# A change to a kernel

A Trainium2 kernel in raw Bass. Each change is traced through the code before it is run; then its result is given, and at the end why.

## The inputs

The reference program's inputs, by name, type and shape:

~~~text
L0_attn_x: float32 [8, 512, 128]
L0_attn_qkv_w: float32 [384, 128]
L0_attn_out_w: float32 [128, 128]
L0_attn_hex_w: float32 [6, 128]
L0_attn_hamming_lambda_logit: float32 []
L0_attn_q6_w: float32 [6, 128]
L0_attn_transforms: float32 [7, 6, 6]
L0_attn_transform_weights: float32 [16, 7]
L0_attn_scale_logit: float32 []
L0_attn_sips_alpha: float32 [1]
L0_attn_sips_beta: float32 [1]
L0_ffn_W_r: float32 [128, 128]
L0_ffn_W_k: float32 [128, 128]
L0_ffn_W_v: float32 [128, 128]
L0_ffn_mu_r: float32 [128]
L0_ffn_mu_k: float32 [128]
~~~

## The kernel

This version passes the check below. Parts that the changes do not touch are left out, as marked.

~~~python
from contextlib import ExitStack
import concourse.bass as bass
from concourse import mybir
from concourse.alu_op_type import AluOpType as ALU
ACT = mybir.ActivationFunctionType
AX = mybir.AxisListType
F32 = mybir.dt.float32
BF16 = mybir.dt.bfloat16
DVE0_ONES = 1
DVE0_BETA = 6
DVE0_WEIGHTS = 10
DVE0_TWMAX = 12
# ... lines 13 to 18 left out
P = 128
LEVELS = 3
# ... lines 21 to 23 left out
QUADS = 4
PAIRS_PER_QUAD = 5
PAIRS = QUADS * PAIRS_PER_QUAD
LAST_OF_GROUP = [1, 1, 3, 3, 4]
PAIR_BUFFERS = 10
PSUM_PAIRS = 3
BIAS_LAG = 1
# ... lines 31 to 67 stand in the diff
        return self.start(b, act) + self.of(uses[:uses.index(use) + 1], act)
    def before(self, b, use):
        n = self.uses(b).index(use)
        if n:
            last = self.uses(b)[n - 1]
# ... lines 73 to 79 stand in the diff
          alpha, beta, w_r, w_k, w_v, mu_r, mu_k, out):
    B, T, D = x.shape
    H, NT = transform_weights.shape
    NB = hex_w.shape[0]
    HD = D // H
    JB = T // P
    assert D == P and H == 4 * QUADS and JB == 4 and B % 2 == 0
    QK_ROWS = LEVELS * LEVELS * HD
    LAT_ROWS = LEVELS * LEVELS * NB
    SHIFT_ROW = 2 * LAT_ROWS
    BIAS_ROWS = SHIFT_ROW + LEVELS
    HEX_J, HEX_I = 32, 96
    NP = HD * 2
    side_units = Side(B)
    with ExitStack() as ctx:
        def sb(name, shape, dt=F32):
            return ctx.enter_context(nc.sbuf_tensor(name, shape, dt))
        def sem(name):
            return ctx.enter_context(nc.semaphore(name))
        raw = ctx.enter_context(nc.psum_tensor("raw", [P, PSUM_PAIRS, 1024], F32))
        side_bank = ctx.enter_context(nc.psum_tensor("side_bank", [P, 512], F32))
        sums = ctx.enter_context(nc.psum_tensor("sums", [P, 512], F32))
        ident = sb("ident", [P, P])
        wqT = sb("wqT", [P, P])
        wkT = sb("wkT", [P, P])
        wvT = sb("wvT", [P, P])
# ... lines 106 to 109 left out
        w_fT = sb("w_fT", [P, P])
# ... lines 111 to 127 left out
        q_stack = [sb(f"q_stack{n}", [QK_ROWS, H * T], BF16) for n in range(2)]
        k_stack = [sb(f"k_stack{n}", [QK_ROWS, H * T], BF16) for n in range(2)]
        i_stack = [sb(f"i_stack{n}", [BIAS_ROWS, H * T], BF16) for n in range(2)]
        j_stack = [sb(f"j_stack{n}", [BIAS_ROWS, T], BF16) for n in range(2)]
        values = [sb(f"values{n}", [P, JB, H, 32]) for n in range(2)]
# ... lines 133 to 135 left out
        ones = probs[:, 8, 1, :]
        ones_rows = probs[0:H, 7].rearrange("p u i -> p (u i)").bitcast(BF16)[:, 0:LEVELS * T]
# ... lines 138 to 144 stand in the diff
        x_res = sb("x_res", [P, JB, D])
        sums_sb = sb("sums_sb", [P, 2, T])
        den_inv = sb("den_inv", [P, 2, JB, H // 2])
        attnT = sb("attnT", [P, T])
# ... lines 149 to 155 left out
        x1T = sb("x1T", [P, 1 + T])
        gated = sb("gated", [P, JB, D])
# ... lines 158 to 168 stand in the diff
        s_wT = sem("w_transposed")
        s_pool0 = sem("pool_setup")
# ... lines 171 to 177 left out
        bias_ready = sem("bias_ready")
# ... lines 179 to 183 left out
        dve_unit = sem("dve_unit")
        act_unit = sem("act_unit")
        dve_freed = sem("dve_freed")
        act_freed = sem("act_freed")
# ... lines 188 to 196 stand in the diff
        den_done, attn_done = sem("den_done"), sem("attn_done")
        res_done = sem("res_done")
# ... lines 199 to 204 left out
        stored = sem("stored")
# ... lines 206 to 210 left out
        def tail_bank(stage, half):
            s = {"sums_T": 0, "attn_T": 1, "y": 2, "x1_T": 0, "kk": 1, "rr": 2, "kv": 0}[stage]
            return raw[:, s, 512 * half:512 * (half + 1)]
# ... lines 214 to 221 stand in the diff
            quad, p = divmod(t, PAIRS_PER_QUAD)
            if p < 2:
                return [[(4 * quad + r, 0, 0, T)] for r in (2 * p, 2 * p + 1)]
# ... lines 225 to 234 left out
        def stand_alone(eng):
            eng.sem_inc(passed, 1)
        @block.sync
        def _(sp):
# ... lines 239 to 255 left out
            sp.dma_start(mu[:, 1:2], mu_k.rearrange("(p a) -> p a", a=1)).then_inc(s_w_late, 16)
            sp.wait_ge(s_ones_d, 16)
# ... lines 258 to 322 stand in the diff
                load_stack(G, 0, first_g, (0, 4))
                sp.wait_ge(s_consts, 1)
                for n in range(2):
                    sp.dma_start(j_stack[n][SHIFT_ROW:BIAS_ROWS, :], shift_row).then_inc(s_const_rows, 16)
                for kind in (Q, K, G):
# ... lines 328 to 341 stand in the diff
                    store(b - 1)
            def store(n):
# ... lines 344 to 357 stand in the diff
            sp.wait_ge(stored, 16 * (B + 1))
        @block.tensor
        def _(pe):
            def mm(o, lhsT, rhs, start=True, stop=True, **kw):
                return nc.tensor.matmul(o, lhsT, rhs, start=start, stop=stop, **kw)
            def scores(b, par, t):
                first = isinstance(b, int) and b == 0
                if first and t == 0:
                    pe.wait_ge(first_qk, 16 * (STACK_DMAS[Q] + STACK_DMAS[K]))
                elif first and t == PAIRS_PER_QUAD:
                    pe.wait_ge(second_in, 16 * (STACK_DMAS[Q] + STACK_DMAS[K] + STACK_DMAS[G]))
                elif t == (2 * PAIRS_PER_QUAD if first else 0):
                    pe.wait_ge(stack_in[Q], 16 * STACK_DMAS[Q] * (b + 1))
                    pe.wait_ge(stack_in[K], 16 * STACK_DMAS[K] * (b + 1))
                if first and t < PSUM_PAIRS:
                    pe.wait_ge(s_dve0, DVE0_END if t else DVE0_WEIGHTS)
                else:
                    before = t - PSUM_PAIRS if t >= PSUM_PAIRS else \
                        max(o for o in range(PAIRS) if o % PSUM_PAIRS == t) - PAIRS
                    pe.wait_ge(scores_done, PAIRS * b + before + 1)
                for u, bank in enumerate(pair_units(t)):
                    for h, jb, at, n in bank:
                        last = mm(raw[:, t % PSUM_PAIRS, 512 * u + at:512 * u + at + n],
                                  k_stack[par][:, h * T + jb * P:h * T + (jb + 1) * P],
                                  q_stack[par][:, h * T + jb * P:(h + 1) * T])
                last.then_inc(raw_ready, 1)
            def biases(b, par, t):
                first = isinstance(b, int) and b == 0
# ... lines 386 to 398 left out
                last.then_inc(bias_ready, 1)
            def weighted(b, par, t):
                quad, p = divmod(t, PAIRS_PER_QUAD)
# ... lines 402 to 408 stand in the diff
                def head(r, a, z):
                    return pair_probs(first_pair + (r // 2 if p < 4 else 0))[:, r % 2 if p < 4 else r // 2, a:z]
                jb, first, cols_of = [
# ... lines 412 to 414 left out
                for r in range(4):
                    rhs = cols_of(r)
                    last = mm(sums[32 * r:32 * r + 32, first:first + rhs.shape[-1]],
# ... lines 418 to 423 stand in the diff
                return last
            def four_transposes(o, src):
                for n in range(JB):
# ... lines 427 to 452 stand in the diff
                    pe.wait_ge(sums_read, 2 * pv + 1 + k)
                    last = four_transposes(o, lambda n: sums_sb[:, k, n * P:(n + 1) * P])
                elif use == "aT":
                    pe.wait_ge(dve_freed, side_units.through(b, "oT1"))
                    last = four_transposes(o, lambda n: attn[:, n, :])
                elif use == "y":
                    pe.wait_ge(dve_freed, side_units.through(b, "aT"))
# ... lines 460 to 472 left out
                elif use == "kv":
                    pe.wait_ge(kact_done, pv + 1)
                    last = four(o, k_act, w_vT[:])
                last.then_inc(done, 1)
            def values_of(b, par, step):
# ... lines 478 to 496 stand in the diff
                    values_of(b, par, t)
                    if t not in AHEAD_FIRST:
                        ahead()
            def transposed(out, names):
                for n, src in enumerate(names):
# ... lines 502 to 513 stand in the diff
            pe.wait_ge(s_dve0, DVE0_TWT)
            for e in range(NB):
                last = mm(raw[0:NB, 1, 512 + e * H:512 + (e + 1) * H],
# ... lines 517 to 535 stand in the diff
                for n in blocks:
                    last = nc.tensor.transpose(o[:, n * P:(n + 1) * P], src(n), ident[:])
                return last
            pe.wait_ge(sums_read, 2 * B - 1)
            pe.wait_ge(dve_freed, side_units.start(B, False))
            transposes(side_bank, lambda n: sums_sb[:, 0, n * P:(n + 1) * P],
                       range(JB)).then_inc(tail["first_sums_T"], 1)
# ... lines 543 to 578 left out
        def _(act):
            def tanh(b, t):
                act.wait_ge(raw_ready, PAIRS * b + t + 1)
                if not (isinstance(b, int) and b == 0 and t < PAIR_BUFFERS):
                    act.wait_ge(pv_done, PAIRS * b + last_of_group(t) - PAIR_BUFFERS + 1)
                nc.scalar.activation(pair_probs(t), raw[:, t % PSUM_PAIRS, :].rearrange("p (u i) -> p u i", u=2),
                                     ACT.Tanh).then_inc(tanh_done, 1)
            def exp(b, t):
# ... lines 587 to 599 stand in the diff
                elif use == "rr":
                    ins = nc.scalar.activation(r_tanh[:].rearrange("p n c -> p (n c)"), o, ACT.Tanh, scale=0.5)
                ins.then_inc(act_freed, 1)
                if use == "kk":
# ... lines 604 to 634 stand in the diff
            for half, (_, _, cs) in enumerate(HALVES):
                act.wait_ge(tail["attn_T"], half + 1)
                nc.scalar.activation(attnT[:, cs], tail_bank("attn_T", half)[:, cs], ACT.Copy).then_inc(tail["attn_T_out"], 1)
# ... lines 638 to 651 left out
        def _(pool):
# ... lines 653 to 675 left out
            def rest(n, kind):
                pool.wait_ge(hi_done[kind], n + 1)
                nc.gpsimd.tensor_tensor(whole[:, kind, :], feats[:] if kind == J else whole[:, kind, :],
                                        parts[:, kind, 0, :], ALU.subtract).then_inc(rest_done[kind], 1)
            def lo(n, kind):
                pool.wait_ge(mid_done[kind], n + 1)
                nc.gpsimd.tensor_tensor(parts[:, kind, 2, :], whole[:, kind, :], parts[:, kind, 1, :],
                                        ALU.subtract).then_inc(lo_done[kind], 1)
            def inv_std(n, which):
                m = 2 * n + which
                pool.wait_ge(aggr_done, JB * (m + 1))
                stand_alone(pool)
                nc.gpsimd.tensor_scalar(var_eps[:], mean_var[:, :, 1], LN_EPS, None, ALU.add).then_inc(eps_done, 1)
                pool.wait_ge(eps_done, m + 1)
# ... lines 690 to 695 stand in the diff
                pool.wait_ge(centred, m + 1)
                nc.gpsimd.tensor_tensor(dst[:], dst[:], rstd[:].unsqueeze(2).broadcast_to([P, JB, D]),
                                        ALU.mult).then_inc(norm_done, 1)
# ... lines 699 to 722 stand in the diff
            inv_std(B - 2, 1)
            norm(B - 2, 1)
            for after, done, m in (("aggr", "rstd", 2 * B - 2), ("aggr2", "rstd2", 2 * B)):
# ... lines 726 to 733 left out
        def _(dve):
            made = [0]
            def link(ins):
                made[0] += 1
                ins.then_inc(s_dve0, 1)
                dve.wait_ge(s_dve0, made[0])
# ... lines 740 to 742 left out
            def main(b, t):
                dve.wait_ge(bias_ready, PAIRS * b + t + 1)
                dve.wait_ge(tanh_done, PAIRS * b + t + 1)
                o = pair_probs(t)
# ... lines 747 to 759 stand in the diff
                    v.tensor_scalar(whole[:, Q, :], o, cols[:, 2:3], None, ALU.mult).then_inc(dve_freed, 1)
# ... lines 761 to 796 stand in the diff
                v.tensor_tensor(dst, o[:, :, :, 0:HD],
# ... lines 798 to 804 stand in the diff
                else:
# ... lines 806 to 808 left out
            def moments(n, which):
                dve.wait_ge(bn_done, JB * (2 * n + which + 1))
                stand_alone(dve)
# ... lines 812 to 835 stand in the diff
                    if t == VALUES_STEPS[PAIRS // 2 - 1]:
                        sums_out(b, 0)
# ... lines 838 to 844 stand in the diff
                dve.wait_ge(hi_done[kind], 1)
                w = whole[:, kind, :]
                v.tensor_tensor(w, w, parts[:, kind, 0, :], ALU.subtract).then_inc(rest_done[kind], 1)
            def lo_here(kind):
                dve.wait_ge(mid_done[kind], 1)
                v.tensor_tensor(parts[:, kind, 2, :], whole[:, kind, :], parts[:, kind, 1, :],
                                ALU.subtract).then_inc(lo_done[kind], 1)
            parity = [0]
# ... lines 853 to 920 left out
            link(v.tensor_copy(shift_col[:, 1], shift_f[:, 0:1]))
# ... lines 922 to 928 stand in the diff
                    src = w_nat[:, 3, :].rearrange("p (k s r d) -> p k s r d", k=2, s=2, r=4)[:, k, s]
                    dst = wo_perm.rearrange("p (k r s d) -> p k r s d", k=2, s=2, r=4)[:, k, :, s]
# ... lines 931 to 935 left out
            for n, w in enumerate((w_r_mix, w_k_mix)):
                src = raw[:, 2, (n + 1) * P:(n + 2) * P]
                link(v.tensor_scalar(w[0][:], src, mu[:, n:n + 1], None, ALU.mult))
# ... lines 939 to 949 stand in the diff
                return o.rearrange("p (n q m) -> p n q m", n=JB, m=NP)
            def divide(k, bs, o, made, done):
                v.reciprocal(den_inv[:, k, bs], o[:, bs, :, HD]).then_inc(tail["den"], 1)
                dve.wait_ge(tail["den"], made)
                dst = attn[:].rearrange("p n (k q d) -> p n k q d", k=2, d=HD)[:, bs, k]
                v.tensor_tensor(dst, o[:, bs, :, 0:HD],
                                den_inv[:, k, bs].unsqueeze(3).broadcast_to([P, bs.stop - bs.start, H // 2, HD]),
                                ALU.mult).then_inc(tail[done], 1)
# ... lines 958 to 987 left out
            for half, (blocks, bs, cs) in enumerate(HALVES):
                dve.wait_ge(tail["sig"], half + 1)
                dve.wait_ge(tail["kv"], half + 1)
                kv = tail_bank("kv", half).rearrange("p (n c) -> p n c", c=D)
# ... lines 992 to 1020 left out
~~~

## The check

Each version is built for the chip and then run in the instruction-level simulator with its race detector on. The run must end, and the outputs must be finite and agree with the reference within bounds. A version can fail by a data race, a semaphore race, a deadlock, NaN or inf, wrong values, a read of memory that it has not written, or a refusal by the build. The simulator fills memory that was never written with NaN and refuses most reads of bytes that still belong to an earlier tile.

## Change 1, to the kernel above

~~~diff
--- before.py
+++ after.py
@@ -31,37 +31,40 @@
 EXP_LAG = 3
 VALUES_STEPS = [6, 7, 7, 9, 11, 11, 12, 13, 14, 15, 16, 18, 19, 19, 19, 20, 20, 24, 25, 25]
 Q, K, J, G = range(4)
-PREP_UNITS = {0: ["xT"], 1: ["F"], 2: ["q"], 3: ["G"], 5: ["k"], 6: ["v"]}
-POST_UNITS = {4: ["oT0"], 7: ["oT1"], 9: ["aT"], 11: ["y"], 14: ["x1T"], 16: ["kk"], 17: ["rr"], 18: ["kv"]}
+PREP_UNITS = {0: ["xT2"], 2: ["q2"], 3: ["k2"], 5: ["F2"], 12: ["G2"]}
+X_LOAD = 10
+VALUES_UNITS = {7: ["v1"]}
+POST_UNITS = {1: ["oT0"], 6: ["oT1"], 8: ["aT"], 10: ["y"], 14: ["x1T"], 16: ["kk"], 17: ["rr"], 18: ["kv"]}
 AHEAD_FIRST = [2, 3, 4, 7, 9, 18]
-ACT_UNITS = {"F", "kk", "rr"}
-def period_uses(post, prep):
-    uses = []
-    for t in range(PAIRS):
-        uses += PREP_UNITS.get(t, []) if prep else []
-        uses += POST_UNITS.get(t, []) if post else []
-    return uses
+ACT_UNITS = {"F1", "F2", "kk", "rr"}
+FIRST_UNITS = ["xT1", "q1", "k1", "F1", "G1", "v1", "xT2", "q2", "k2", "F2", "G2"]
+def units_at(t, post, prep, values):
+    return (PREP_UNITS.get(t, []) if prep else []) + (VALUES_UNITS.get(t, []) if values else []) \
+        + (POST_UNITS.get(t, []) if post else [])
+def period_uses(post, prep, values):
+    return [use for t in range(PAIRS) for use in units_at(t, post, prep, values)]
 class Side:
     def __init__(self, batches):
         self.last = batches - 1
-        self.prologue = ["xT", "q", "k", "F", "G", "v"]
-        self.first = period_uses(False, True)
-        self.steady = period_uses(True, True)
-        self.end = self.epilogue = period_uses(True, False)
+        self.steady = period_uses(True, True, True)
+        self.special = {-1: FIRST_UNITS, 0: period_uses(False, True, True),
+                        self.last - 1: period_uses(True, False, True), self.last: period_uses(True, False, False),
+                        self.last + 1: period_uses(True, False, False)}
     def uses(self, b):
-        if not isinstance(b, int):
-            return self.steady
-        return {-1: self.prologue, 0: self.first, self.last: self.end,
-                self.last + 1: self.epilogue}.get(b, self.steady)
+        return self.special.get(b, self.steady) if isinstance(b, int) else self.steady
     @staticmethod
     def of(uses, act):
         return sum((u in ACT_UNITS) == act for u in uses)
     def start(self, b, act):
         if isinstance(b, int) and b < 1:
-            return 0 if b < 0 else self.of(self.prologue, act)
-        if isinstance(b, int) and b > self.last:
-            return self.start(self.last, act) + self.of(self.end, act)
-        return (b - 1) * self.of(self.steady, act) + self.of(self.prologue + self.first, act)
+            return 0 if b < 0 else self.of(self.uses(-1), act)
+        if isinstance(b, int) and b >= self.last:
+            return self.start(b - 1, act) + self.of(self.uses(b - 1), act)
+        return (b - 1) * self.of(self.steady, act) + self.of(self.uses(-1) + self.uses(0), act)
+    def made(self, n, use):
+        if use == "v" or isinstance(n, int) and n == 0:
+            return self.through(n - 1, use + "1")
+        return self.through(n - 2, use + "2")
     def through(self, b, use):
         act = use in ACT_UNITS
         uses = self.uses(b)
@@ -73,7 +76,7 @@
             return last in ACT_UNITS, self.through(b, last)
         if isinstance(b, int) and b < 0:
             return None
-        last = (self.uses(b - 1) if isinstance(b, int) else self.steady)[-1]
+        last = self.uses(b - 1 if isinstance(b, int) else b)[-1]
         assert last not in ACT_UNITS
         return False, self.start(b, False)
 def build(nc, x, qkv_w, out_w, hex_w, lam_logit, q6_w, transforms, transform_weights, scale_logit,
@@ -138,7 +141,7 @@
         shift_row = probs[0:1, 6].rearrange("p u i -> p (u i)").bitcast(BF16)[:, 0:LEVELS * T] \
             .rearrange("p (l i) -> p l i", l=LEVELS)
         x_nat = sb("x_nat", [P, JB, D])
-        xT = sb("xT", [P, T])
+        xT = [sb(f"xT{n}", [P, T]) for n in range(2)]
         feats = sb("feats", [P, T])
         whole = sb("whole", [P, 4, T])
         parts = sb("parts", [P, 4, LEVELS, T], BF16)
@@ -158,11 +161,12 @@
         k_act = sb("k_act", [P, T])
         r_tanh = sb("r_tanh", [P, JB, D])
         final = sb("final", [P, JB, D])
-        q_rows = nc.dram_tensor("q_rows", [LEVELS, LEVELS, P, T], BF16, kind="Internal").ap()
-        k_rows = nc.dram_tensor("k_rows", [LEVELS, LEVELS, P, T], BF16, kind="Internal").ap()
-        j_rows = nc.dram_tensor("j_rows", [LEVELS, P, T], BF16, kind="Internal").ap()
-        lattice_i = nc.dram_tensor("lattice_i", [LEVELS, LEVELS, NB * H, T], BF16, kind="Internal").ap()
-        hamming_i = nc.dram_tensor("hamming_i", [LEVELS, LEVELS, NB, T], BF16, kind="Internal").ap()
+        q_rows = [nc.dram_tensor(f"q_rows{n}", [LEVELS, P, T], BF16, kind="Internal").ap() for n in range(2)]
+        k_rows = [nc.dram_tensor(f"k_rows{n}", [2 * LEVELS - 1, P, T], BF16, kind="Internal").ap() for n in range(2)]
+        j_rows = [nc.dram_tensor(f"j_rows{n}", [LEVELS, P, T], BF16, kind="Internal").ap() for n in range(2)]
+        lattice_i = [nc.dram_tensor(f"lattice_i{n}", [LEVELS, NB * H, T], BF16, kind="Internal").ap()
+                     for n in range(2)]
+        hamming_i = [nc.dram_tensor(f"hamming_i{n}", [LEVELS, NB, T], BF16, kind="Internal").ap() for n in range(2)]
         ones_dram = nc.dram_tensor("ones_dram", [H, LEVELS * T], BF16, kind="Internal").ap()
         s_w, s_wf, s_w_late = sem("w_in"), sem("feature_w_in"), sem("late_w_in")
         s_beta, s_small, s_ident, s_zero = sem("beta_in"), sem("small_in"), sem("ident_made"), sem("zeroed")
@@ -188,9 +192,9 @@
         x_in = sem("x_in")
         hi_done, mid_done = [sem(f"hi_done{n}") for n in range(4)], [sem(f"mid_done{n}") for n in range(4)]
         rest_done, lo_done = [sem(f"rest_done{n}") for n in range(4)], [sem(f"lo_done{n}") for n in range(4)]
-        SCR_DMAS = [LEVELS, LEVELS, 1, 2 * LEVELS]
+        SCR_DMAS = [1, 2, 1, 2]
         scr_in = [sem(f"scratch_in{n}") for n in range(4)]
-        STACK_DMAS = [1, 1, 2, 2]
+        STACK_DMAS = [LEVELS, LEVELS, 2, 2 * LEVELS]
         stack_in = [sem(f"stack_in{n}") for n in range(4)]
         first_qk, first_g, second_in = sem("first_qk_in"), sem("first_g_in"), sem("second_in")
         xres_in = sem("xres_in")
@@ -214,8 +218,8 @@
         passed = sem("passed")
         block = ctx.enter_context(nc.Block())
         def side_place(b, use):
-            if isinstance(b, int) and b < 0 and use in ("q", "k"):
-                u = "qk".index(use)
+            if use in ("q1", "k1"):
+                u = "qk".index(use[0])
                 return raw[:, 2, 512 * u:512 * (u + 1)]
             return side_bank[:]
         def pair_units(t):
@@ -258,65 +262,76 @@
             for n in range(2):
                 sp.dma_start(i_stack[n][SHIFT_ROW:BIAS_ROWS, :],
                              ones_dram.rearrange("h (l i) -> l h i", l=LEVELS)).then_inc(s_const_rows, 16)
-            def to_dram(kind):
+            def to_dram(kind, par):
                 done = scr_in[kind]
-                if kind == J:
-                    sp.dma_start(j_rows.rearrange("l p i -> p l i"), parts[:, J]).then_inc(done, 16)
-                    return
-                for copy in range(LEVELS):
-                    if kind == Q:
-                        sp.dma_start(q_rows[copy].rearrange("l p i -> p l i"), parts[:, Q]).then_inc(done, 16)
-                    elif kind == K:
-                        sp.dma_start(k_rows[:, copy].rearrange("l p i -> p l i"), parts[:, K]).then_inc(done, 16)
-                    else:
-                        sp.dma_start(lattice_i[copy].rearrange("l p i -> p l i"),
-                                     parts[0:NB * H, G]).then_inc(done, 16)
-                        sp.dma_start(hamming_i[copy].rearrange("l p i -> p l i"),
-                                     parts[HEX_I:HEX_I + NB, G]).then_inc(done, 16)
+                if kind == Q:
+                    sp.dma_start(q_rows[par].rearrange("l p i -> p l i"), parts[:, Q]).then_inc(done, 16)
+                elif kind == K:
+                    sp.dma_start(k_rows[par][0:LEVELS].rearrange("l p i -> p l i"), parts[:, K]).then_inc(done, 16)
+                    sp.dma_start(k_rows[par][LEVELS:].rearrange("l p i -> p l i"),
+                                 parts[:, K, 0:LEVELS - 1]).then_inc(done, 16)
+                elif kind == J:
+                    sp.dma_start(j_rows[par].rearrange("l p i -> p l i"), parts[:, J]).then_inc(done, 16)
+                else:
+                    sp.dma_start(lattice_i[par].rearrange("l p i -> p l i"), parts[0:NB * H, G]).then_inc(done, 16)
+                    sp.dma_start(hamming_i[par].rearrange("l p i -> p l i"),
+                                 parts[HEX_I:HEX_I + NB, G]).then_inc(done, 16)
             def load_stack(kind, par, ready, heads=(0, H)):
                 first, n = heads[0] * T, (heads[1] - heads[0]) * T
                 if kind in (Q, K):
-                    src = (q_rows if kind == Q else k_rows).rearrange("a b (d h) i -> (a b d) (h i)", h=H)
-                    sp.dma_start((q_stack if kind == Q else k_stack)[par][:, first:first + n],
-                                 src[:, first:first + n]).then_inc(ready, 16)
+                    rows = LEVELS * HD
+                    for copy in range(LEVELS):
+                        levels = q_rows[par] if kind == Q else k_rows[par][copy:copy + LEVELS]
+                        src = levels.rearrange("l (d h) i -> (l d) (h i)", h=H)
+                        sp.dma_start((q_stack if kind == Q else k_stack)[par][copy * rows:(copy + 1) * rows,
+                                                                             first:first + n],
+                                     src[:, first:first + n]).then_inc(ready, 16)
                 if kind == J:
                     for at, row in ((0, 0), (LAT_ROWS, HEX_J)):
                         sp.dma_start(j_stack[par][at:at + LAT_ROWS, :],
-                                     j_rows[:, row:row + LEVELS * NB, :]).then_inc(ready, 16)
+                                     j_rows[par][:, row:row + LEVELS * NB, :]).then_inc(ready, 16)
                 if kind == G:
-                    sp.dma_start(i_stack[par][0:LAT_ROWS, first:first + n],
-                                 lattice_i.rearrange("a l (e h) i -> (a l e) (h i)", h=H)[:, first:first + n]
-                                 ).then_inc(ready, 16)
-                    sp.dma_start(i_stack[par][LAT_ROWS:SHIFT_ROW, first:first + n].rearrange("e (h i) -> e h i", i=T),
-                                 hamming_i.rearrange("a l e i -> (a l e) i").unsqueeze(1)
-                                 .broadcast_to([LAT_ROWS, n // T, T])).then_inc(ready, 16)
-            def stacks(n, par):
+                    rows = LEVELS * NB
+                    for copy in range(LEVELS):
+                        at = copy * rows
+                        sp.dma_start(i_stack[par][at:at + rows, first:first + n],
+                                     lattice_i[par].rearrange("l (e h) i -> (l e) (h i)", h=H)[:, first:first + n]
+                                     ).then_inc(ready, 16)
+                        at += LAT_ROWS
+                        sp.dma_start(i_stack[par][at:at + rows, first:first + n].rearrange("e (h i) -> e h i", i=T),
+                                     hamming_i[par].rearrange("l e i -> (l e) i").unsqueeze(1)
+                                     .broadcast_to([rows, n // T, T])).then_inc(ready, 16)
+            def write_rows(n, par):
+                for kind in (Q, K, J, G):
+                    sp.wait_ge(lo_done[kind], n + 1)
+                    to_dram(kind, par)
+                    stand_alone(sp)
+            def load_stacks(n, par):
                 if isinstance(n, int) and n == 1:
                     sp.wait_ge(first_qk, 16 * (STACK_DMAS[Q] + STACK_DMAS[K]))
                     sp.wait_ge(first_g, 16 * STACK_DMAS[G])
                     sp.wait_ge(second_in, 16 * (STACK_DMAS[Q] + STACK_DMAS[K] + STACK_DMAS[G]))
-                if not (isinstance(n, int) and n < 2):
+                else:
                     sp.wait_ge(raw_ready, PAIRS * (n - 1))
                     stand_alone(sp)
-                    sp.wait_ge(bias_ready, PAIRS * (n - 1))
+                for kind in (Q, K, J, G):
+                    if kind == J and not (isinstance(n, int) and n == 1):
+                        sp.wait_ge(bias_ready, PAIRS * (n - 1))
+                        stand_alone(sp)
+                    sp.wait_ge(stack_in[kind], 16 * STACK_DMAS[kind] * n)
                     stand_alone(sp)
-                for kind in (J, G, Q, K):
-                    sp.wait_ge(lo_done[kind], n + 1)
-                    stand_alone(sp)
-                    sp.wait_ge(stack_in[kind], 16 * STACK_DMAS[kind] * n)
-                    to_dram(kind)
                     sp.wait_ge(scr_in[kind], 16 * SCR_DMAS[kind] * (n + 1))
                     load_stack(kind, par, stack_in[kind])
             def first_stacks():
                 for kind in (Q, K):
                     sp.wait_ge(lo_done[kind], 1)
-                    to_dram(kind)
+                    to_dram(kind, 0)
                 for kind in (Q, K):
                     sp.wait_ge(scr_in[kind], 16 * SCR_DMAS[kind])
                     load_stack(kind, 0, first_qk, (0, 4))
                 for kind in (J, G):
                     sp.wait_ge(lo_done[kind], 1)
-                    to_dram(kind)
+                    to_dram(kind, 0)
                 sp.wait_ge(scr_in[J], 16 * SCR_DMAS[J])
                 load_stack(J, 0, stack_in[J])
                 sp.wait_ge(scr_in[G], 16 * SCR_DMAS[G])
@@ -328,14 +343,17 @@
                     load_stack(kind, 0, second_in, (4, 8))
                 for kind in (Q, K, G):
                     load_stack(kind, 0, stack_in[kind], (8, H))
-            def period(b, par, post, prep):
+                write_rows(1, 1)
+            def period(b, par, post, prep, load=True):
                 if post:
                     sp.wait_ge(dve_freed, side_units.start(b, False))
                     stand_alone(sp)
                     sp.dma_start(x_res[:], x[b - 1].rearrange("(n p) c -> p n c", p=P)).then_inc(xres_in, 16)
+                if load:
+                    load_stacks(b + 1, 1 - par)
                 if prep:
-                    stacks(b + 1, 1 - par)
-                if post and not prep:
+                    write_rows(b + 2, par)
+                if post and not load:
                     sp.wait_ge(dve_freed, side_units.through(b, "y"))
                     sp.dma_start(x_res[:], x[b].rearrange("(n p) c -> p n c", p=P)).then_inc(xres_in, 16)
                 if post:
@@ -344,14 +362,14 @@
                 sp.wait_ge(norm_done, 2 * (n + 1))
                 stand_alone(sp)
                 sp.dma_start(out[n].rearrange("(n p) c -> p n c", p=P), final[:]).then_inc(stored, 16)
-                sp.wait_ge(stored, 16 * (n + 1))
-                stand_alone(sp)
             first_stacks()
             period(0, 0, False, True)
-            with sp.Fori(1, B - 2, 2) as i:
+            with sp.Fori(1, B - 4, 2) as i:
                 period(i, 1, True, True)
                 period(i + 1, 0, True, True)
-            period(B - 1, 1, True, False)
+            period(B - 3, 1, True, True)
+            period(B - 2, 0, True, False)
+            period(B - 1, 1, True, False, False)
             for half, (_, bs, _) in enumerate(HALVES):
                 sp.wait_ge(tail["final"], half + 1)
                 sp.dma_start(out[B - 1].rearrange("(n p) c -> p n c", p=P)[:, bs], final[:, bs]).then_inc(stored, 16)
@@ -402,7 +420,7 @@
                 k, s = divmod(quad, 2)
                 pe.wait_ge(mask_done, PAIRS * b + last_of_group(t) + 1)
                 if t == 0:
-                    pe.wait_ge(dve_freed, side_units.through(b - 1, "v"))
+                    pe.wait_ge(dve_freed, side_units.made(b, "v"))
                 if t == PAIRS // 2 or (t == 0 and not (isinstance(b, int) and b == 0)):
                     pe.wait_ge(sums_read, 2 * b + k)
                 first_pair = last_of_group(t) - (1 if p < 4 else 0)
@@ -418,6 +436,8 @@
                               values[par][:, jb, 4 * quad + r, :], rhs, start=(s == 0 and p == 0),
                               stop=(s == 1 and p == PAIRS_PER_QUAD - 1), skip_group_check=True)
                 last.then_inc(pv_done, 1)
+            def xT_of(b, use):
+                return xT[(parity[0] + int(use[-1])) % 2]
             def four(o, lhsT, rhs):
                 for n in range(JB):
                     last = mm(o[:, n * P:(n + 1) * P], lhsT[:, n * P:(n + 1) * P], rhs)
@@ -427,26 +447,26 @@
                     last = nc.tensor.transpose(o[:, n * P:(n + 1) * P], src(n), ident[:])
                 return last
             def side(b, use):
-                nx, pv = b + 1, b - 1
+                pv = b - 1
                 o = side_place(b, use)
                 before = side_units.before(b, use)
-                if use == "F" and isinstance(b, int) and b < 0:
-                    pe.wait_ge(dve_freed, side_units.through(b, "xT"))
+                if use == "F1":
+                    pe.wait_ge(dve_freed, side_units.through(b, "xT1"))
                 elif before:
                     pe.wait_ge(act_freed if before[0] else dve_freed, before[1])
                 done = act_unit if use in ACT_UNITS else dve_unit
-                if use == "xT":
-                    pe.wait_ge(x_in, 16 * (nx + 1))
+                if use in ("xT1", "xT2"):
+                    pe.wait_ge(x_in, 16 * (b + int(use[-1]) + 1))
                     last = four_transposes(o, lambda n: x_nat[:, n, :])
-                elif use in ("q", "k"):
-                    pe.wait_ge(dve_freed, side_units.through(b, "xT"))
-                    last = mm(o, wqT[:] if use == "q" else wkT[:], xT[:])
-                elif use == "F":
-                    last = mm(o, w_fT[:], xT[:])
-                elif use == "v":
-                    last = four(o, xT, wvT[:])
-                elif use == "G":
-                    pe.wait_ge(act_freed, side_units.through(b, "F"))
+                elif use in ("q1", "q2", "k1", "k2"):
+                    pe.wait_ge(dve_freed, side_units.through(b, "xT" + use[-1]))
+                    last = mm(o, wqT[:] if use[0] == "q" else wkT[:], xT_of(b, use)[:])
+                elif use in ("F1", "F2"):
+                    last = mm(o, w_fT[:], xT_of(b, use)[:])
+                elif use == "v1":
+                    last = four(o, xT_of(b, use), wvT[:])
+                elif use in ("G1", "G2"):
+                    pe.wait_ge(act_freed, side_units.through(b, "F" + use[-1]))
                     last = mm(o, lat_map[:], feats[:])
                 elif use in ("oT0", "oT1"):
                     k = int(use[-1])
@@ -478,19 +498,22 @@
                 for t in range(PAIRS):
                     if VALUES_STEPS[t] == step:
                         weighted(b, par, t)
-            def period(b, par, post, prep):
+            parity = [1]
+            def period(b, par, post, prep, values=True):
+                parity[0] = par
                 for t in range(PAIRS):
                     def ahead():
                         if t + 1 < PAIRS:
-                            scores(b, par, t + 1)
-                        elif prep:
+                            if t or post:
+                                scores(b, par, t + 1)
+                        elif values:
                             scores(b + 1, 1 - par, 0)
                     if t >= BIAS_LAG or post:
                         batch, pair = lagged(b, t, BIAS_LAG)
                         biases(batch, par if t >= BIAS_LAG else 1 - par, pair)
                     if t in AHEAD_FIRST:
                         ahead()
-                    for use in (PREP_UNITS.get(t, []) if prep else []) + (POST_UNITS.get(t, []) if post else []):
+                    for use in units_at(t, post, prep, values):
                         side(b, use)
                     if post:
                         values_of(b - 1, 1 - par, t + PAIRS)
@@ -502,12 +525,12 @@
                     last = nc.tensor.transpose(out[:, n * P:(n + 1) * P], src, ident[:])
                 return last
             pe.wait_ge(s_ident, 1)
-            side(-1, "xT")
+            side(-1, "xT1")
             pe.wait_ge(s_w, 16)
             pe.wait_ge(s_wf, 16 * 3)
             transposed(raw[:, 0], [w_nat[:, n, :] for n in (0, 1, 7, 2)]).then_inc(s_wT, 1)
             pe.wait_ge(s_dve0, DVE0_WEIGHTS)
-            for use in ("q", "k", "F"):
+            for use in ("q1", "k1", "F1"):
                 side(-1, use)
             pe.wait_ge(s_dve0, DVE0_TW)
             nc.tensor.transpose(raw[0:NT, 1, 0:H], tw[:], ident[0:H, 0:H]).then_inc(s_twT, 1)
@@ -517,19 +540,25 @@
                           tr_sb[:].rearrange("t (d e) -> t d e", e=NB)[:, :, e], twT[:])
             last.then_inc(s_lat, 1)
             pe.wait_ge(s_dve0, DVE0_LATTICE)
-            side(-1, "G")
+            side(-1, "G1")
             pe.wait_ge(s_dve0, DVE0_ABS)
             mm(raw[:, 1, 0:H], ones[0:NB, 0:P], lat_abs[:]).then_inc(s_bound, 1)
-            side(-1, "v")
+            side(-1, "v1")
             scores(0, 0, 0)
             pe.wait_ge(s_w_late, 16 * 6)
             pe.wait_ge(s_zero, 2)
             transposed(raw[:, 2], [wo_perm] + [w_nat[:, n, :] for n in (4, 5, 6)]).then_inc(s_wT, 1)
+            for use in ("xT2", "q2", "k2", "F2"):
+                side(-1, use)
+            scores(0, 0, 1)
+            side(-1, "G2")
             period(0, 0, False, True)
-            with pe.Fori(1, B - 2, 2) as i:
+            with pe.Fori(1, B - 4, 2) as i:
                 period(i, 1, True, True)
                 period(i + 1, 0, True, True)
-            period(B - 1, 1, True, False)
+            period(B - 3, 1, True, True)
+            period(B - 2, 0, True, False)
+            period(B - 1, 1, True, False, False)
             for t in range(PAIRS - BIAS_LAG, PAIRS):
                 biases(B - 1, 1, t)
             def transposes(o, src, blocks):
@@ -587,13 +616,11 @@
                 act.wait_ge(scores_done, PAIRS * b + t + 1)
                 nc.scalar.activation(pair_probs(t), pair_probs(t), ACT.Exp).then_inc(exp_done, 1)
             def side(b, use):
-                nx, pv = b + 1, b - 1
-                early = isinstance(b, int) and b < 0
                 o = side_place(b, use)
                 act.wait_ge(act_unit, side_units.through(b, use))
-                if use == "F":
-                    if not early:
-                        act.wait_ge(lo_done[J], nx)
+                if use in ("F1", "F2"):
+                    if use == "F2":
+                        act.wait_ge(lo_done[J], b + 2)
                     ins = nc.scalar.activation(feats[:], o, ACT.Tanh)
                 elif use == "kk":
                     ins = nc.scalar.activation(k_act[:], o, ACT.Relu)
@@ -604,31 +631,38 @@
                     act.wait_ge(act_freed, side_units.through(b, "kk"))
                     nc.scalar.activation(k_act[:], k_act[:], ACT.Square).then_inc(kact_done, 1)
             def sides(b, t, post, prep):
-                for use in (PREP_UNITS.get(t, []) if prep else []) + (POST_UNITS.get(t, []) if post else []):
+                for use in units_at(t, post, prep, False):
                     if use in ACT_UNITS:
                         side(b, use)
+            def x_load(n, b, use):
+                act.wait_ge(dve_unit, side_units.through(b, use))
+                act.dma_start(x_nat[:], x[n].rearrange("(n p) c -> p n c", p=P)).then_inc(x_in, 16)
             def period(b, par, post, prep):
-                if prep:
-                    act.wait_ge(dve_unit, side_units.start(b, False))
-                    act.dma_start(x_nat[:], x[b + 1].rearrange("(n p) c -> p n c", p=P)).then_inc(x_in, 16)
                 for t in range(PAIRS):
                     tanh(b, t)
                     if t >= EXP_LAG or post:
                         exp(*lagged(b, t, EXP_LAG))
                     sides(b, t, post, prep)
+                    if t == X_LOAD and prep and not (isinstance(b, int) and b == B - 3):
+                        x_load(b + 3, b, "xT2")
+            x_load(1, -1, "xT1")
             act.wait_ge(s_small, 16 * 5)
             nc.scalar.activation(tanhs[:], scal[:, 0:2], ACT.Tanh, scale=0.5).then_inc(s_tanhs, 1)
             act.wait_ge(s_dve0, DVE0_TWMAX)
             nc.scalar.activation(tw_exp[:], tw[:], ACT.Exp, bias=tw_max[:], scale=1.0 / TEMP,
                                  accum_out=tw_sum[:]).then_inc(s_twexp, 1)
-            side(-1, "F")
+            side(-1, "F1")
+            x_load(2, -1, "xT2")
             act.wait_ge(s_dve0, DVE0_SHIFT)
             nc.scalar.activation(shift_row, shift_col[0:1].broadcast_to([1, LEVELS, T]),
                                  ACT.Copy).then_inc(s_consts, 1)
+            side(-1, "F2")
             period(0, 0, False, True)
-            with act.Fori(1, B - 2, 2) as i:
+            with act.Fori(1, B - 4, 2) as i:
                 period(i, 1, True, True)
                 period(i + 1, 0, True, True)
+            period(B - 3, 1, True, True)
+            period(B - 2, 0, True, False)
             period(B - 1, 1, True, False)
             for t in range(PAIRS - EXP_LAG, PAIRS):
                 exp(B - 1, t)
@@ -690,6 +724,9 @@
                 nc.gpsimd.tensor_tensor(rstd[:], var_eps[:], minus_half[:], ALU.pow).then_inc(rstd_done, 1)
             def norm(n, which):
                 dst, m = x1 if which == 0 else final, 2 * n + which
+                if which == 1 and not (isinstance(n, int) and n == 0):
+                    pool.wait_ge(stored, 16 * n)
+                    stand_alone(pool)
                 nc.gpsimd.tensor_tensor(dst[:], res[:], mean_var[:, :, 0:1].broadcast_to([P, JB, D]),
                                         ALU.subtract).then_inc(centred, 1)
                 pool.wait_ge(rstd_done, m + 1)
@@ -699,24 +736,34 @@
             def gated_residual(n):
                 pool.wait_ge(dve_freed, side_units.through(n + 1, "kv"))
                 nc.gpsimd.tensor_tensor(res[:], gated[:], x1[:], ALU.add).then_inc(gate_done, 1)
-            PREP = {2: [(rest, J)], 3: [(rest, G)], 4: [(rest, Q), (lo, J)], 5: [(lo, G)], 6: [(rest, K), (lo, Q)],
-                    8: [(lo, K)]}
-            POST = {11: [(inv_std, 0)], 12: [(norm, 0)], 18: [(gated_residual,)], 19: [(inv_std, 1), (norm, 1)]}
+            PREP = {6: [(rest, Q)], 10: [(lo, Q), (rest, K)], 13: [(lo, K), (rest, J)], 14: [(rest, G)],
+                    16: [(lo, J)], 17: [(lo, G)]}
+            POST = {10: [(inv_std, 0)], 11: [(norm, 0)], 18: [(gated_residual,)], 19: [(inv_std, 1), (norm, 1)]}
             def period(b, par, post, prep):
                 for t in range(PAIRS):
                     if t >= EXP_LAG or post:
                         mask(*lagged(b, t, EXP_LAG))
                     for stage, *a in PREP.get(t, []) if prep else []:
-                        stage(b + 1, *a)
+                        stage(b + 2, *a)
                     for stage, *a in POST.get(t, []) if post and (prep or t < PAIRS - 1) else []:
                         stage(b - 1, *a)
             for kind in (K, J):
                 rest(0, kind)
                 lo(0, kind)
+            rest(1, Q)
+            rest(1, K)
+            lo(1, Q)
+            rest(1, J)
+            lo(1, K)
+            rest(1, G)
+            lo(1, J)
+            lo(1, G)
             period(0, 0, False, True)
-            with pool.Fori(1, B - 2, 2) as i:
+            with pool.Fori(1, B - 4, 2) as i:
                 period(i, 1, True, True)
                 period(i + 1, 0, True, True)
+            period(B - 3, 1, True, True)
+            period(B - 2, 0, True, False)
             period(B - 1, 1, True, False)
             for t in range(PAIRS - EXP_LAG, PAIRS):
                 mask(B - 1, t)
@@ -747,13 +794,16 @@
                 v.scalar_tensor_tensor(out=o, in0=o, scalar=scal[:, 2:3],
                                        in1=raw[:, t % PSUM_PAIRS, :].rearrange("p (u i) -> p u i", u=2),
                                        op0=ALU.mult, op1=ALU.add).then_inc(scores_done, 1)
-            def unit(b, use):
+            def unit(n, use):
+                dve.wait_ge(dve_unit, side_units.made(n, use))
+                return side_place(n, use + "1" if isinstance(n, int) and n == 0 else use)
+            def unit_of(b, use):
                 dve.wait_ge(dve_unit, side_units.through(b, use))
-                return side_place(b, use)
+                return side_bank[:]
             def x_out(n):
-                v.tensor_copy(xT[:], unit(n - 1, "xT")).then_inc(dve_freed, 1)
+                v.tensor_copy(xT[parity[0]][:], unit(n, "xT")).then_inc(dve_freed, 1)
             def projected(n, kind):
-                o = unit(n - 1, "qk"[kind])
+                o = unit(n, "qk"[kind])
                 if not (isinstance(n, int) and n == 0):
                     dve.wait_ge(lo_done[kind], n)
                 if kind == Q:
@@ -761,36 +811,37 @@
                 else:
                     v.tensor_copy(whole[:, K, :], o).then_inc(dve_freed, 1)
             def hi(n, kind):
-                if kind in (Q, K):
-                    dve.wait_ge(dve_freed, side_units.through(n - 1, "qk"[kind]))
-                elif kind == G:
-                    dve.wait_ge(dve_freed, side_units.through(n - 1, "G"))
+                if kind == J:
+                    dve.wait_ge(act_freed, side_units.made(n, "F"))
                 else:
-                    dve.wait_ge(act_freed, side_units.through(n - 1, "F"))
+                    dve.wait_ge(dve_freed, side_units.made(n, {Q: "q", K: "k", G: "G"}[kind]))
                 if not (isinstance(n, int) and n == 0):
                     dve.wait_ge(scr_in[kind], 16 * SCR_DMAS[kind] * n)
-                v.tensor_copy(parts[:, kind, 0, :], feats[:] if kind == J else whole[:, kind, :]).then_inc(hi_done[kind], 1)
+                v.tensor_copy(parts[:, kind, 0, :],
+                              feats[:] if kind == J else whole[:, kind, :]).then_inc(hi_done[kind], 1)
             def mid(n, kind):
                 dve.wait_ge(rest_done[kind], n + 1)
                 v.tensor_copy(parts[:, kind, 1, :], whole[:, kind, :]).then_inc(mid_done[kind], 1)
             def values_in(n):
-                o = unit(n - 1, "v")
+                o = unit(n, "v")
                 if isinstance(n, int) and n < 2:
                     dve.wait_ge(s_pool0, 3 + 4)
                 else:
                     dve.wait_ge(pv_done, PAIRS * (n - 1))
                 for s in range(2):
-                    dst = values[parity[0]][:].rearrange("p j (k s r) m -> p (j k) s r m", k=2, s=2)
+                    dst = values[1 - parity[0]][:].rearrange("p j (k s r) m -> p (j k) s r m", k=2, s=2)
                     src = o.rearrange("p (j s r d) -> p j s r d", s=2, r=4, d=HD)
                     last = v.tensor_copy(dst[:, :, s, :, NP * s:NP * s + HD], src[:, :, s])
                 last.then_inc(dve_freed, 1)
             def features_i(n):
-                v.tensor_copy(whole[:, G, :], unit(n - 1, "G")).then_inc(dve_freed, 1)
+                if not (isinstance(n, int) and n == 0):
+                    dve.wait_ge(lo_done[G], n)
+                v.tensor_copy(whole[:, G, :], unit(n, "G")).then_inc(dve_freed, 1)
             def sums_out(n, k):
                 dve.wait_ge(pv_done, PAIRS * n + (k + 1) * PAIRS // 2)
                 v.tensor_copy(sums_sb[:, k, :], sums[:]).then_inc(sums_read, 1)
             def normalise(n, k):
-                o = unit(n + 1, f"oT{k}").rearrange("p (n q m) -> p n q m", n=JB, m=NP)
+                o = unit_of(n + 1, f"oT{k}").rearrange("p (n q m) -> p n q m", n=JB, m=NP)
                 v.reciprocal(den_inv[:, k], o[:, :, :, HD]).then_inc(den_done, 1)
                 dve.wait_ge(den_done, 2 * n + k + 1)
                 dst = attn[:].rearrange("p n (k q d) -> p n k q d", k=2, d=HD)[:, :, k]
@@ -798,7 +849,7 @@
                                 den_inv[:, k].unsqueeze(3).broadcast_to([P, JB, H // 2, HD]),
                                 ALU.mult).then_inc(dve_freed, 1)
             def attn_out(n):
-                v.tensor_copy(attnT[:], unit(n + 1, "aT")).then_inc(dve_freed, 1)
+                v.tensor_copy(attnT[:], unit_of(n + 1, "aT")).then_inc(dve_freed, 1)
             def stats(n, which, half):
                 if which == 0:
                     dve.wait_ge(dve_freed, side_units.through(n + 1, "y"))
@@ -812,24 +863,23 @@
                 for blk in range(JB):
                     v.bn_aggr(mean_var[:, blk, :], bn[:, blk, :]).then_inc(aggr_done, 1)
             def residual(n):
-                o = unit(n + 1, "y").rearrange("p (n c) -> p n c", n=JB)
+                o = unit_of(n + 1, "y").rearrange("p (n c) -> p n c", n=JB)
                 dve.wait_ge(xres_in, 16 * (n + 1))
                 v.tensor_tensor(res[:], o, x_res[:], ALU.add).then_inc(dve_freed, 1)
             def x1_out(n):
-                v.tensor_copy(x1T[:, 1:1 + T], unit(n + 1, "x1T")).then_inc(dve_freed, 1)
+                v.tensor_copy(x1T[:, 1:1 + T], unit_of(n + 1, "x1T")).then_inc(dve_freed, 1)
             def gate(n):
-                o = unit(n + 1, "kv").rearrange("p (n c) -> p n c", n=JB)
+                o = unit_of(n + 1, "kv").rearrange("p (n c) -> p n c", n=JB)
                 dve.wait_ge(act_freed, side_units.through(n + 1, "rr"))
                 v.scalar_tensor_tensor(out=gated[:], in0=r_tanh[:], scalar=1.0, in1=o, op0=ALU.add,
                                        op1=ALU.mult).then_inc(dve_freed, 1)
-            PREP = {0: [(x_out,)], 2: [(projected, Q), (hi, J)], 3: [(features_i,), (hi, G)],
-                    4: [(hi, Q), (mid, J)], 5: [(projected, K), (mid, G)], 6: [(values_in,), (hi, K), (mid, Q)],
-                    8: [(mid, K)]}
-            POST = {4: [(normalise, 0)], 7: [(normalise, 1)], 9: [(attn_out,)],
-                    11: [(residual,), (stats, 0, 0), (stats, 0, 1), (moments, 0)], 14: [(x1_out,)],
+            PREP = {0: [(x_out,)], 2: [(projected, Q)], 3: [(projected, K)], 5: [(hi, Q)], 9: [(mid, Q), (hi, K)],
+                    11: [(mid, K), (hi, J)], 12: [(features_i,)], 13: [(hi, G)], 15: [(mid, J)], 17: [(mid, G)]}
+            POST = {1: [(normalise, 0)], 6: [(normalise, 1)], 8: [(attn_out,)],
+                    10: [(residual,), (stats, 0, 0), (stats, 0, 1), (moments, 0)], 14: [(x1_out,)],
                     18: [(gate,)], 19: [(stats, 1, 0), (stats, 1, 1), (moments, 1)]}
-            def period(b, par, post, prep):
-                parity[0] = 1 - par
+            def period(b, par, post, prep, values=True):
+                parity[0] = par
                 for t in range(PAIRS):
                     if t == VALUES_STEPS[-1] - PAIRS and post:
                         sums_out(b - 1, 1)
@@ -838,7 +888,9 @@
                     if t >= BIAS_LAG or post:
                         main(*lagged(b, t, BIAS_LAG))
                     for stage, *a in PREP.get(t, []) if prep else []:
-                        stage(b + 1, *a)
+                        stage(b + 2, *a)
+                    if values and t in VALUES_UNITS:
+                        values_in(b + 1)
                     for stage, *a in POST.get(t, []) if post else []:
                         stage(b - 1, *a)
             def rest_here(kind):
@@ -922,7 +974,9 @@
             link(v.tensor_tensor(shift_f[:, 1:2], shift_f[:, 0:1], shift_col[:, 1], ALU.subtract))
             link(v.tensor_copy(shift_col[:, 2], shift_f[:, 1:2]))
             mark(DVE0_SHIFT)
+            parity[0] = 1
             values_in(0)
+            parity[0] = 0
             dve.wait_ge(s_w_late, 16 * 6)
             for k in range(2):
                 for s in range(2):
@@ -939,11 +993,26 @@
                 link(v.tensor_scalar(w[1][:], src, mu_prev[:, n:n + 1], None, ALU.mult))
             link(v.tensor_scalar(w_vT[:], raw[:, 2, 3 * P:4 * P], 0.5, None, ALU.mult))
             mark(DVE0_END)
+            parity[0] = 1
+            x_out(1)
+            projected(1, Q)
+            hi(1, Q)
+            projected(1, K)
+            hi(1, K)
+            mid(1, Q)
+            hi(1, J)
+            mid(1, K)
+            features_i(1)
+            hi(1, G)
+            mid(1, J)
+            mid(1, G)
             period(0, 0, False, True)
-            with dve.Fori(1, B - 2, 2) as i:
+            with dve.Fori(1, B - 4, 2) as i:
                 period(i, 1, True, True)
                 period(i + 1, 0, True, True)
-            period(B - 1, 1, True, False)
+            period(B - 3, 1, True, True)
+            period(B - 2, 0, True, False)
+            period(B - 1, 1, True, False, False)
             for t in range(PAIRS - BIAS_LAG, PAIRS):
                 main(B - 1, t)
             def split_heads(o):
~~~

### Trace

1. Hunks in order.
 - Unit tables: PREP now makes units of batch b+2 (xT2, q2, k2, F2, G2); v1 is made at t=7 for b+1; Side is rewritten and gains `made`.
 - Buffers: xT becomes two tiles; the DRAM scratch gets two parities and smaller row sets.
 - Semaphore counts: SCR_DMAS [1,2,1,2], STACK_DMAS [3,3,2,6].
 - sync: `write_rows` and `load_stacks` split; the `stored` waits move to pool.
 - tensor: `side`, `ahead`, setup order. scalar: `x_load`. gpsimd: PREP, `norm`. vector: PREP, setup, `parity`.
 - All loops become Fori(1, B-4, 2) with two peeled periods.

2. Unit counts. FIRST_UNITS holds 11 units: 9 DVE, 2 ACT. The steady list by t: xT2(0), oT0(1), q2(2), k2(3), F2(5), oT1(6), v1(7), aT(8), y(10), G2(12), x1T(14), kk(16), rr(17), kv(18). That is 11 DVE and 3 ACT. `special` fills B-2 with (post, no prep, values) and B-1 with post only; `start` for b >= last recurses through `uses(b-1)`. For b = B-2, the formula uses (b-1) = B-3 steady periods, covering 1..B-3. This agrees. Period 0's last use is G2, a DVE unit, so the assert holds; with b symbolic, `before` takes steady's kv. For i=1 symbolic the predecessor count is `start(b, False)`, correct.

3. Is Fori(1, B-4, 2) with body i, i+1 matched to the peel at B-3? If the old Fori(1, B-2, 2) was followed by B-1, its end is either exclusive or inclusive of the last start. Old: i=1,3,...,B-3 covers 1..B-2, with B-2 exclusive since B-2 is even. New: i=1,...,B-5 covers 1..B-4, followed by B-3. This closes.

4. `made(n, use)`: for n symbolic, `through(n-2, "q2")`. The caller passes n=b+2, so b results. For n=1, through(-1,"q2") indexes FIRST_UNITS. For n=0, through(-1,"q1"). "v": through(n-1,"v1"); in `weighted`, made(b,"v") is through(b-1,"v1"), and b=0 gives the prologue. `unit(n, "v")` calls `side_place(n, "v")`, giving side_bank; n=0 passes "v1", also side_bank. `unit(0,"q")` gives "q1", raw bank 2, while `unit(1,"q")` gives "q", side_bank; the PE side for "q2" is also side_bank. They match.

5. Is the prologue order in FIRST_UNITS the issue order? PE: xT1, q1, k1, F1, G1, v1, xT2, q2, k2, F2, G2. DVE printed: values_in(0), then x_out(1), projected Q and K, features_i(1). The earlier x_out(0), projected(0), features_i(0) are in lines left out. `before` for xT2 waits on v1 freed, count 5 (xT1, q1, k1, G1, v1). F1 waits only for xT1 freed; it writes side_bank after the copy out, while q1 and k1 are in raw. G1 waits act_freed 1. This closes.

6. xT parity. DVE `x_out(n)` writes xT[parity]. In period b DVE parity is par = b%2, so batch b+2 goes to xT[b%2]. PE xT_of: (parity + 1)%2 for v1, i.e. batch b+1, and parity for "2". For b=-1, PE parity is 1: xT1 is xT[0], xT2 is xT[1]. For x_out(1) DVE sets parity 1, so xT[1]. x_out(0) runs in left-out lines with `parity = [0]`, so xT[0]. Reuse: x_out(b+2) at t=0 overwrites xT[b%2], last read by v1 of period b-1 at t=7; DVE values_in waited on that unit. Covered. values: values[1-parity]: in period b, batch b+1 goes to 1-par; prologue parity 1 gives values[0]. values_in(b+1) waits pv_done PAIRS*b, meaning all weighted of batch b-1, which shares that buffer. VALUES_STEPS extends to step 25, t=5 of the next period, before v1 at t=7. On DVE sums_out(b-1,1) comes earlier too. No cycle.

7. x_nat loads on the ACT queue. x_load(1) waits xT1's dve_unit, so PE has read x_nat; x_load(2,-1,"xT2") likewise. Period b at t=10 loads b+3 after xT2 of period b. PE xT2 waits x_in 16*(b+3): loads 0,1,...,b+2 make b+3. The prologue load 0 is in left-out lines, presumably the same as before. Period B-3 skips its load; prep there needs batch B-1, loaded in period B-4. Inside the loop the last i+1 is B-4, loading B-1. Legal. ACT blocking: x_load(2) waits xT2, which on PE follows `pe.wait_ge(s_w_late)`, `s_zero`, and the DVE values_in(0). scores(0,0,0) precedes it and waits first_qk and DVE0_WEIGHTS. However, ACT issues SHIFT's `shift_row` after x_load(2).

8. Does that ACT order close a cycle? x_load(2,-1,"xT2") waits for PE's xT2; PE's xT2 waits v1 freed by DVE `values_in(0)`, which follows `mark(DVE0_SHIFT)`. DVE's values_in waits v1 unit and s_pool0 only. v1 precedes scores(0,0,0) on PE; scores waits first_qk, which sync fills from lo_done Q,K. PE then waits s_w_late and s_zero. Sync issues shift_row's DMA after `s_consts`, following first_qk, J, G and first_g loads, so nothing before PE's xT2 needs s_consts. s_w_late DMAs stand earlier on sync. After xT2, ACT does shift_row. DVE's own earlier chain to DVE0_SHIFT needs ACT's F1 and s_twexp, both before. No cycle.

9. shift_row lives in probs slot 6, ones in slots 7 and 8. The PE reads `ones` before. First tanh into slot 6 is ACT at t=6; the DMA from shift_row must be done. Previously equal. Unaffected by order except that lines 326 onward wait is partly unseen; s_const_rows gates biases in left-out lines.

10. Prologue for batch 1: DVE after DVE0_END does x_out(1). PE: `for use in xT2,q2,k2,F2`; then scores(0,0,1), which waits s_dve0 DVE0_END and writes raw slot 1, then G2. q2 waits xT2's freed. F2's `before` is k2, freed by projected(1,K). ACT side(-1,"F2") waits lo_done[J] >= 1, from Pool lo(0,J). DVE: hi(1,Q) waits scr_in[Q] 16; projected(1,K) waits lo_done[K] 1. mid(1,Q) waits rest_done[Q] 2 from Pool rest(1,Q). rest(1,Q) waits hi_done[Q] 2. Pool order: rest Q, rest K, lo Q, rest J, lo K, rest G, lo J, lo G. DVE order: hi Q, hi K, mid Q, hi J, mid K, features, hi G, mid J, mid G. Each pool wait is met by the matching earlier DVE step. DVE's hi(1,J) needs scr_in[J] 16, from sync's to_dram J after first_qk loads. hi(1,G): scr_in[G] 32. All supplied by first_stacks without PE. features_i(1) waits G2; G2 on PE comes after scores(0,0,1) and needs F2 freed; F2 by ACT after shift. Good. whole[:,Q] write in projected(1,Q) waits lo_done[Q] 1; hi(1,Q) waits dve_freed.

11. parts overwrites: hi of level 0 waits scr_in of the previous write, mid and lo follow by chain. feats: F2 waits lo_done[J] b+2, so rest J of the previous batch has read feats and lo done. G's matmul read feats earlier: G2 of the previous period is before F2 on PE, and act waits act_unit. But hi(n,J) on DVE reads feats, and `rest` reads it: covered by lo_done. Nothing open.

12. Sync in period 0: load_stacks(1,1) waits first_qk, first_g and second_in, then stack_in[kind] 16*STACK_DMAS*1, then scr_in 2 counts. write_rows(1,1) runs at the end of first_stacks. Could two outstanding counts on scr_in mix? write_rows(n) for batch n is issued after lo_done n+1; parts' reuse means DVE `hi` waited scr_in 16*SCR*n, so the earlier write completed before the later. Ordered. scratch reuse: write_rows(b+2, par) overwrites rows parity b%2, last read by load_stacks(b). load_stacks(b+1) in the same period waits stack_in 16*STACK*(b+1), i.e. the load of b completed, for every kind. Batch 0's partial loads: stack_in covers only the last part for Q,K,G, but first_qk, first_g and second_in are waited in load_stacks(1). Covers.

13. Loads into stack (b+1): waits raw_ready PAIRS*b, all scores of batch b-1; bias_ready PAIRS*b for J and G. Biases of batch b-1 run one lagged into period b, fine. Scores of b+1 pair 0 is at the end of period b. With G's six DMAs and Q/K's three on one semaphore, a later batch's load waits full counts before issuing. PE waits stack_in[Q] 48*(b+1). first_g is 16*6 and constants follow. k_rows: rows [k0,k1,k2,k0,k1]; copy c takes c..c+2, so q levels 0..2 pair with rotated k levels; sum over copies covers all nine pairs. G: lattice copies tile l=0..2 each time, as the former lattice_i[copy]; old i ordering (a l e). j ordering: j_rows[:, row:row+18] has unchanged form, [3 levels, LEVELS*NB rows], repeating per row; unchanged. Consistent.

14. Row arithmetic: HD=8, rows 24, QK_ROWS 72; source `(l d) (h i)` is 24 rows. DMA partition slices at 24 and 48 are legal for DMA. `parts[:, K, 0:LEVELS-1]` matches two k_rows levels.

15. store: the `stored` self-wait leaves sync; Pool `norm(n,1)` waits 16*n before writing `final`. In loops n=b-1, stores 0..n-1. The B-2 epilogue norm(B-2,1) waits 16*(B-2). The tail writes `final` in left-out code by DVE or Pool; does it wait for store(B-2)? Sync in period B-1 ends with store(B-1 - 1) = `store(b - 1)`, waiting norm_done 2*(B-1). Formerly `stored` was waited by sync, before the tail's DMA; the tail's writers of `final` had to have a wait of their own, in lines left out. These are not printed.

16. Semaphore races: `stored` has sync's increments; the store of n follows norm_done, which Pool gated on stored 16*n, so consecutive stores are ordered. The first tail DMA follows tail["final"]; its order against store(B-2) rests on unseen lines. A final wait for 16*(B+1) needs all of them, so it is unambiguous.

17. Pool order versus DVE: DVE PREP t: hi Q 5, mid Q and hi K 9, mid K and hi J 11, hi G 13, mid J 15, mid G 17. Pool: rest Q 6, lo Q and rest K 10, lo K and rest J 13, rest G 14, lo J 16, lo G 17. mid J at 15 needs rest J, issued at Pool t=13. Pool mask at t is lagged 3 pairs, mask(t-3) needing exp. At Pool t=13, mask 10 waits exp of pair 10, issued by ACT at t=13 after tanh 13, needing raw_ready 13: PE at t=12. PE's t=12 G2 needs `before` y freed and F2. DVE at 12 features_i waits G2. mid J at DVE 15 needs Pool 13, no later PE step. Fine. mid G at 17 needs rest G at Pool 14, mask 11. Fine. POST inv_std 0 at Pool 10 needs DVE moments at 10. x1T at PE 14 needs norm at Pool 11: fine. kk at PE 16, ACT 16.

18. PE in period 0 at t=0: `if t or post` skips scores(0,0,1), already issued. In the prologue that score must fit raw slot 1 once setup reads end; DVE0_END covers it. No PE–DVE cycle: DVE0_END precedes x_out(1), though F2 and xT2 are before scores(0,0,1). xT2's PE wait is v1 freed, prior to END. q2 waits x_out(1), after END; END needs transposed(raw 2), already issued.

19. Weighing. No printed step leads to a failure. The riskiest new access is the removed `stored` wait against `final`, closed by `pool.wait_ge(stored, 16 * n)` for the loop, with the tail unseen. Next is the parity-shared DRAM rows, closed by `stack_in` waits. The forecast is a pass, with residual doubt on the tail's write of `final`.

Verdict before the run: it passes the check (chance of passing: 69 in 100).

### Result

The version deadlocked.

~~~text
DeadlockException: Deadlock detected!
simulate(): machine quiescent with 45 timeline(s) still parked — deadlock:
  core 0 I-2568: parked on SemWait { wait: SyncWait { sync_type: semaphore, id: 121, ant_name: Some("scores_done"), wait_mode: sem_ge_imm, wait_value: Some(151), wait_reg: None }, receive_overhead_ns: 29 }
  core 0 I-3549: parked on SemWait { wait: SyncWait { sync_type: semaphore, id: 118, ant_name: Some("raw_ready"), wait_mode: sem_ge_imm, wait_value: Some(154), wait_reg: None }, receive_overhead_ns: 4 }
  core 0 I-4295: parked on SemWait { wait: SyncWait { sync_type: semaphore, id: 163, ant_name: Some("aggr_done"), wait_mode: sem_ge_imm, 
~~~

## Trying a fix

PE parks on `scores_done` 151 (20*7+10+1: scores of pair 13, batch 7), ACT on `raw_ready` 154 (tanh of that pair); the message is cut before the `aggr_done` value. With B = 8, which fits, this is period B-1. The new Pool call `period(B - 2, 0, True, False)` meets `if post and (prep or t < PAIRS - 1)`, so `inv_std` and `norm` of batch B-3, which=1, are skipped; the closing calls serve only B-2. `norm_done` stops at 2*(B-2)-1. Sync parks in `store(B - 3)` and never issues the `x_res` load that `residual(B-2)` awaits at DVE t=10. So `main` of pair 10 and Pool's `inv_std(B-2, 0)` starve. Period B-2 must run its t=19 stages; only B-1 may defer them. Testing b there keeps all calls unchanged.

~~~diff
--- before.py
+++ after.py
@@ -746,5 +746,6 @@
                     for stage, *a in PREP.get(t, []) if prep else []:
                         stage(b + 2, *a)
-                    for stage, *a in POST.get(t, []) if post and (prep or t < PAIRS - 1) else []:
+                    last = isinstance(b, int) and b == B - 1
+                    for stage, *a in POST.get(t, []) if post and not (last and t == PAIRS - 1) else []:
                         stage(b - 1, *a)
             for kind in (K, J):
~~~

Pool now supplies `norm_done` 2*(B-2), so sync can store batch B-3 and load `x_res` for B-2; the later `eps_done`, `rstd_done` and `centred` counts agree again. The added norm waits `stored` 16*(B-3), supplied by the store in period B-3, so no cycle appears. Period B-1 still defers to the closing calls. The remaining risk is the unprinted tail, whose write of `final` may have leaned on sync's removed `stored` wait, or another fault this deadlock hid. Chance of passing: 82 in 100.

The patched version passed the check.

The pass confirms that the missing `t = 19` stages blocked the kernel; the patched version was not run on a chip. The patch cures the fault: it issues `inv_std(B - 3, 1)` and `norm(B - 3, 1)` and adds no wait beyond those the two stages carry. It gives up no part of the change. The same two calls placed after `period(B - 2, 0, True, False)` would be another place to mend, which no run tested.

## Why change 1 failed

What decides is a count: each `store(n)` waits for `norm_done` 2 * (n + 1), so each batch needs both norms. Before the change, `period(B - 1, 1, True, False)` was the one Pool period with `post` set and `prep` off, and the calls after it made up its skipped stages. A chip would hang too, since the Trainium skill's page on debugging hangs lists unsatisfiable semaphore waits as a cause.

The trace in hindsight. No step visited Pool's filter `post and (prep or t < PAIRS - 1)`, a printed context line inside a changed hunk. Step 1 reduced gpsimd to "PREP, `norm`", and step 2 checked the peeled periods only against the unit tables.

Step 15 read `norm(n,1)` and the `stored` wait, and named `norm(B-2,1)` after the loop, but did not count `norm_done` against `store`. Step 16 rested on the same omission when it said that Pool gates each store on `stored`: for batch B-3 the gating norm was not issued.

Step 17 traced Pool against DVE for a full period and did not repeat it for `period(B - 2, 0, True, False)`. Step 19's statement that no printed step leads to a failure was therefore false. The doubt in step 15 about the tail's writers of `final` was not the fault; the patched version keeps those lines.

To carry over. When a peeled period is added with a flag turned off, reread every condition that tests that flag on each queue, including unchanged lines, and count the semaphore increments of the peeled periods against the waits of the other queues.
